# A change to a kernel

A Trainium2 kernel in raw Bass. Each change is traced through the code before it is run; then its result is given, and at the end why.

## The inputs

From the reference program:

~~~python
kernel_name = 'mk_gnn_resnorm_d4_gnn_r8_f0e264'
~~~

The reference program's inputs, by name, type and shape:

~~~text
x: float32 [1024, 512]
src: int32 [17408]
dst: int32 [17408]
edge_attr_32: float32 [17408, 32]
edge_attr_4: float32 [17408, 4]
edge_weight: float32 [17408]
L0_gnn_W_gcn: float32 [2, 512, 512]
L0_gnn_b_gcn: float32 [2, 512]
L0_gnn_W_mlp: float32 [2, 512, 512]
L0_gnn_b_mlp: float32 [2, 512]
L1_gnn_Ws: float32 [8, 512, 64]
L1_gnn_Wb: float32 [8, 64]
L1_gnn_a_w: float32 [8, 128]
L1_gnn_a_b: float32 [8]
L2_gnn_W_pre0: float32 [128, 128]
L2_gnn_b_pre0: float32 [128]
L2_gnn_W_pre1: float32 [128, 128]
L2_gnn_W_nd0: float32 [128, 128]
L2_gnn_b_nd0: float32 [128]
L2_gnn_W_nd1: float32 [128, 128]
L2_gnn_W_g1: float32 [256, 256]
L2_gnn_b_g1: float32 [256]
L2_gnn_W_g2: float32 [256, 256]
L2_gnn_b_g2: float32 [256]
L2_gnn_W_f1: float32 [32, 32]
L2_gnn_W_f2: float32 [32, 512]
L2_gnn_W_s1: float32 [384, 32]
L2_gnn_W_s2: float32 [32, 512]
L2_gnn_W_o0: float32 [128, 128]
L2_gnn_b_o0: float32 [128]
L2_gnn_W_o1: float32 [128, 128]
L3_gnn_wc: float32 [512, 512]
L3_gnn_wn: float32 [512, 512]
L3_gnn_bias: float32 [512]
~~~

## The kernel

This version passes the check below. Parts that the changes do not touch are left out, as marked.

~~~python
from contextlib import ExitStack
import concourse.bass as bass
from concourse import mybir
F32 = mybir.dt.float32
BF16 = mybir.dt.bfloat16
I32 = mybir.dt.int32
I16 = mybir.dt.int16
ALU = mybir.AluOpType
ACT = mybir.ActivationFunctionType
AX = mybir.AxisListType.X
P = 128
N = 1024
NB = N // P
D = 512
FB = D // P
E = 17408
TE = E // P
SUP = 256
TPS = SUP // P
S = E // SUP + NB - 1
T = S * TPS
GT = 8
KEYS = NB * NB
T2 = 200
DG = 4
WIN = 4
REC = 39
R_SH, R_W, R_I, R_J = 32, 36, 37, 38
LAYERS = 2
HEADS, DH = 8, 64
# ... lines 31 to 35 left out
def sbuf(c, name, shape, dtype=F32, stack=None):
    return (stack or c.stack).enter_context(c.nc.sbuf_tensor(name, shape, dtype))
def psum(c, name, shape, stack, dtype=F32):
    return stack.enter_context(c.nc.psum_tensor(name, shape, dtype))
def semaphore(c, name):
    got = c.semaphores.enter_context(c.nc.semaphore(name))
    c.used.append(got)
    return got
# ... lines 44 to 51 left out
def chained(engine, finished):
    count, before, mark, size = [0], [0], [0], [0]
    def chain(instruction):
        instruction.then_inc(finished, 1)
        count[0] += 1
        engine.wait_ge(finished, before[0] + count[0])
    def turn(i, per):
        before[0], mark[0], size[0] = i * per, count[0], per
    def close(turns):
        assert count[0] - mark[0] == size[0], (count[0] - mark[0], size[0])
        before[0], count[0] = 0, mark[0] + turns * size[0]
    return chain, turn, close
def constants(c):
    nc = c.nc
    c.iota_row = sbuf(c, "iota_row", [P, P], BF16)
    c.iota_tile = sbuf(c, "iota_tile", [P, T2])
    c.iota_sup = sbuf(c, "iota_sup", [P, S], F32)
    c.ident = sbuf(c, "ident", [P, P])
    c.before = sbuf(c, "before", [P, P])
    c.ones = sbuf(c, "ones", [P, P])
    c.iota_col = sbuf(c, "iota_col", [P, 1])
    made = semaphore(c, "constants_made")
    with nc.Block() as block:
        @block.gpsimd
        def _(pool):
            chain, _, _ = chained(pool, made)
            chain(nc.gpsimd.iota(c.iota_row[:], [[1, P]], base=0, channel_multiplier=0,
                                 allow_small_or_imprecise_dtypes=True))
            chain(nc.gpsimd.iota(c.iota_tile[:], [[1, T2]], base=0, channel_multiplier=0,
# ... lines 81 to 91 left out
                                          base=0, pattern=[[-1, P]], channel_multiplier=1))
def adjacency(c, j, i, n=1):
    return c.pair[:, j * NB + i:j * NB + i + n, 0, :]
def counts(c, j, i, n=1):
    return c.pair[:, j * NB + i:j * NB + i + n, 1, :]
def order_edges(c):
    nc = c.nc
    loaded, loaded_attr, step, attrs_in, attr32_in, filled, dummy_made = (semaphore(c, n) for n in (
        "edges_loaded", "attributes_loaded", "order_step", "attributes_copied", "attributes_32_loaded",
        "records_filled", "empty_record_made"))
    sums_ready, hot_ready, hot_w_ready, hot_used, perm_ready, weights_there = (semaphore(c, n) for n in (
        "prefix_ready", "places_hot", "weights_hot", "places_hot_used", "sorted_ready", "weights_there"))
    w_turned, w_turned_out, w_ready, w_out = (semaphore(c, "first_" + n) for n in (
        "weights_turned", "weights_turned_out", "weights_multiplied", "weights_out"))
# ... lines 106 to 121 stand in the diff
        in_key = sb("in_key", [P, KEYS, TE], BF16)
        ends_at = sb("ends_at", [P, KEYS + 1])
        count = sb("count", [P, KEYS])
        tiles = sb("tiles", [P, KEYS])
# ... lines 126 to 134 stand in the diff
        hot_high = sb("hot_high", [P, HR, DG, 2, T2])
        zero = zeros[:].bitcast(BF16)[:, 0:2 * T2]
        one = sb("one", [P, 1])
        own_end = sb("own_end", [KEYS, KEYS])
        end_of_key = sb("end_of_key", [KEYS, 1])
        past = sb("past", [KEYS, T2])
        counts_ps = psum(c, "counts_ps", [P, 2, KEYS], stack)
        keys_ps = psum(c, "keys_ps", [P, T2], stack)
        perm_ps = psum(c, "perm_ps", [P, 2 * T2], stack)
        w_ps = [psum(c, f"w_ps{f}", [P, D], stack) for f in range(FB)]
# ... lines 145 to 159 stand in the diff
                    .then_inc(attr32_in, 16)
                sp.dma_start(record[:, :, R_SH:R_SH + 4], c.ins["edge_attr_4"].rearrange("(p t) a -> p t a", p=P)) \
                    .then_inc(attr32_in, 16)
# ... lines 163 to 173 stand in the diff
            @block.scalar
            def _(act):
                act.wait_ge(loaded, 32)
# ... lines 177 to 182 stand in the diff
                    if u % FB == FB - 1:
# ... lines 184 to 201 stand in the diff
                nc.vector.memset(one[:], 1.0).then_inc(zero_made, 1)
                nc.vector.memset(ends_at[:, 0:1], 0.0).then_inc(zero_made, 1)
                chain, _, _ = chained(dve, step)
                dve.wait_ge(loaded, 32)
                dve.wait_ge(zero_made, 3)
                chain(nc.vector.tensor_single_scalar(digit_i[:], ends[:], 7, op=ALU.arith_shift_right))
                chain(nc.vector.tensor_copy(high_f[:], digit_i[:]))
                chain(nc.vector.scalar_tensor_tensor(key[:], high_f[:, 1, :], float(NB), high_f[:, 0, :],
                                                     ALU.mult, ALU.add))
                chain(nc.vector.tensor_tensor(
                    in_key[:], key[:].unsqueeze(1).to_broadcast([P, KEYS, TE]),
                    c.iota_row[:, 0:KEYS].unsqueeze(2).to_broadcast([P, KEYS, TE]), ALU.is_equal))
                chain(nc.vector.tensor_tensor_scan(
                    scratch[:, 0:KEYS * TE], one[:].to_broadcast([P, KEYS * TE]),
                    in_key[:].rearrange("p k t -> p (k t)"), 0.0, ALU.mult, ALU.add))
                chain(nc.vector.tensor_copy(ends_at[:, 1:KEYS + 1], upto[:, :, TE - 1]))
                nc.vector.tensor_tensor(count[:], ends_at[:, 1:KEYS + 1], ends_at[:, 0:KEYS], ALU.subtract) \
                    .then_inc(totals_ready, 1)
                chain(nc.vector.tensor_single_scalar(digit_i[:], ends[:], P - 1, op=ALU.bitwise_and))
                chain(nc.vector.tensor_copy(low_f[:], digit_i[:]))
                nc.vector.tensor_copy(c.i_block[:], high_f[:, 0, :])
                chain(nc.vector.scalar_tensor_tensor(code[:], low_f[:, 0, :], float(P), low_f[:, 1, :], ALU.mult,
                                                     ALU.add))
                chain(nc.vector.tensor_scalar(code[:], code[:], float(P * P), None, ALU.add))
                dve.wait_ge(loaded_attr, 16)
                chain(nc.vector.reciprocal(ratio[:], code[:]))
                nc.vector.tensor_tensor(ratio[:], weight[:], ratio[:], ALU.mult).then_inc(ratio_ready, 1)
                dve.wait_ge(sums_ready, 1)
                chain(nc.vector.tensor_scalar(tiles[:], counts_ps[:, 1, :], float(P - 1), None, ALU.add))
                chain(nc.vector.tensor_copy(tiles_i[:], tiles[:]))
                chain(nc.vector.tensor_single_scalar(tiles_i[:], tiles_i[:], 7, op=ALU.arith_shift_right))
                chain(nc.vector.tensor_copy(tiles[:], tiles_i[:]))
                chain(nc.vector.tensor_scalar(tiles[:], tiles[:], 1.0, None, ALU.max))
                chain(nc.vector.tensor_tensor_scan(tile_end[:], one[:].to_broadcast([P, KEYS]), tiles[:], 0.0,
                                                   ALU.mult, ALU.add))
                chain(nc.vector.tensor_tensor(shift[:], tile_end[:], tiles[:], ALU.subtract))
                chain(nc.vector.tensor_scalar(shift[:], shift[:], float(P), -1.0, ALU.mult, ALU.add))
                chain(nc.vector.tensor_tensor(shift[:], shift[:], counts_ps[:, 0, :], ALU.add))
                chain(nc.vector.tensor_tensor(shift[:], shift[:], ends_at[:, 0:KEYS], ALU.subtract))
                def digits(n):
                    at = slice(n * HALF, n * HALF + HALF)
                    chain(nc.vector.tensor_tensor(upto[:, :, at], upto[:, :, at],
                                                  shift[:].unsqueeze(2).to_broadcast([P, KEYS, HALF]), ALU.add))
                    chain(nc.vector.tensor_tensor(upto[:, :, at], upto[:, :, at], in_key[:, :, at], ALU.mult))
                    nc.vector.tensor_reduce(place[:, at], upto[:, :, at].rearrange("p k t -> p t k"), AX, ALU.add) \
                        .then_inc(placed, 1)
                    dve.wait_ge(placed, n + 1)
                    chain(nc.vector.tensor_copy(whole[:, at], place[:, at]))
                    chain(nc.vector.tensor_single_scalar(part[:, at], whole[:, at], 7, op=ALU.arith_shift_right))
# ... lines 251 to 284 stand in the diff
                    pe.wait_ge(c.first_in if l == 0 else c.gcn_in, 32 if l == 0 else c.gcn_inputs_in)
                    for f in range(FB):
                        if l:
                            pe.wait_ge(w_out, (l - 1) * FB + f + 1)
                        for k in range(FB):
                            last = nc.tensor.transpose(w_ps[f][:, k * P:k * P + P],
                                                       c.w_gcn[:, l, k, f * P:f * P + P], c.ident[:])
                        last.then_inc(w_turned, 1)
                    for f in range(FB):
                        pe.wait_ge(w_turned_out, l * FB + FB)
                        for k in range(FB):
                            last = nc.tensor.matmul(w_ps[f][:], w_t[:, l * FB + k, f * P:f * P + P],
                                                    c.w_mlp[:, l, k, :], start=(k == 0), stop=(k == FB - 1))
                        last.then_inc(w_ready, 1)
                multiply(0)
                pe.wait_ge(totals_ready, 1)
                nc.tensor.matmul(counts_ps[:, 0, :], c.before[:], count[:], start=True, stop=True)
# ... lines 302 to 317 stand in the diff
                nc.tensor.matmul(perm_ps[:], zero[:, 0:P], zero, start=False, stop=True).then_inc(perm_ready, 1)
def lasting_memory(c):
    c.recs = sbuf(c, "recs", [P, T, REC])
    c.i_local = sbuf(c, "i_local", [P, T])
    c.pair = sbuf(c, "pair", [P, KEYS + WIN - 1, 2, P])
    c.numbers = sbuf(c, "numbers", [P, NB])
    c.x = sbuf(c, "x_sb", [P, NB, D])
    c.block_reg = sbuf(c, "block_reg", [P, S], I32)
    c.block_of_sup = sbuf(c, "block_of_sup", [P, S], F32)
    c.place_i = sbuf(c, "place_i", [P, TE], I32)
    c.rows = c.nc.dram_tensor("records", [T * P, REC], F32, kind="Internal").ap()
    c.scattered = c.stack.enter_context(c.nc.semaphore("records_scattered"))
def build_adjacency(c):
    nc = c.nc
    GROUPS = T2 // GT
# ... lines 333 to 358 stand in the diff
                pool.wait_ge(decoded, 1)
                for g in range(GROUPS):
                    t = g * GT
                    if g >= 2:
                        pool.wait_ge(weighted, (g - 1) * GT)
                        pool.wait_ge(built, (g - 1) * GT // WIN)
                    for k in range(BY_VECTOR, GT):
                        nc.gpsimd.tensor_scalar(hot_i[:, g % 2, k, 1, :], c.iota_row[:], il[:, t + k:t + k + 1], None,
# ... lines 367 to 375 stand in the diff
                        act.wait_ge(hot_j_ready, 2 * g + 2)
                    if k >= BY_VECTOR:
                        act.wait_ge(hot_i_ready, g * (GT - BY_VECTOR) + k - BY_VECTOR + 1)
                    nc.scalar.activation(hot_i[:, g % 2, k, 0, :], hot_i[:, g % 2, k, 1, :], ACT.Copy,
                                         scale=c.w_sorted[:, t:t + 1]).then_inc(weighted, 1)
# ... lines 381 to 401 stand in the diff
                        dve.wait_ge(built, (g - 1) * GT // WIN)
                    nc.vector.tensor_tensor(
                        hot_j[:, g % 2, :, :], c.iota_row[:].unsqueeze(1).to_broadcast([P, GT, P]),
                        jl[:, t:t + GT].unsqueeze(2).to_broadcast([P, GT, P]), ALU.is_equal).then_inc(hot_j_ready, 1)
                    if g >= 2:
                        dve.wait_ge(weighted, (g - 1) * GT)
                    nc.vector.tensor_tensor(
                        hot_i[:, g % 2, 0:BY_VECTOR, 1, :], c.iota_row[:].unsqueeze(1).to_broadcast([P, BY_VECTOR, P]),
# ... lines 410 to 416 stand in the diff
                for w in range(WINDOWS):
                    k = ahead_key
                    if w + 1 < WINDOWS:
                        ahead_key = key_of(w + 1)
                    dve.wait_ge(built, w + 1)
                    if w:
                        dve.wait_ge(added, w)
                    to = c.pair[:, bass.ds(k, WIN), :, :]
                    nc.vector.tensor_tensor(to, to, built_ps[w % RING][:], ALU.add).then_inc(added, 1)
# ... lines 426 to 445 stand in the diff
                    flat = to[:].rearrange("p k n i -> p (k n i)")
                    for half in range(2):
                        nc.tensor.matmul(flat[:, half * D:half * D + D], zero[:, 0:P], zero[:], start=True, stop=False)
                    for r in range(WIN):
                        t = w * WIN + r
                        g, k = t // GT, t % GT
                        if k == 0:
                            pe.wait_ge(hot_j_ready, 2 * g + 2)
                        pe.wait_ge(weighted, t + 1)
                        if r == 0:
                            out = to[:, 0:1, :, :]
                        else:
                            out = to[:, bass.ds((word >> (2 * r)) & (WIN - 1), 1), :, :]
                        nc.tensor.matmul(out, hot_j[:, g % 2, k, :], hot_i[:, g % 2, k, :, :], start=False, stop=False)
                    for half in range(2):
                        last = nc.tensor.matmul(flat[:, half * D:half * D + 2], zero[:, 0:P], zero[:, 0:2], start=False,
                                                stop=True)
                    last.then_inc(built, 1)
def layer_norm(c, name, stack):
# ... lines 465 to 468 left out
    measured, variance_ready, root_ready = (
        semaphore(c, f"{what}_{name}") for what in ("blocks_measured", "variance_ready", "roots_ready"))
# ... lines 471 to 475 left out
    def scale(dve, chain, y, out):
# ... lines 477 to 484 left out
        for b in range(NB):
            last = nc.vector.tensor_scalar(out(b), y(b), moments[:, b, 0:1], spread[:, b:b + 1],
                                           ALU.subtract, ALU.mult)
        chain(last)
    return measure, root, scale, measured
def gat_inputs(c):
    stack = c.early_stack
    c.early = sbuf(c, "early_weights", [P, LAYERS * FB * D], F32, stack)
    c.w_mlp = c.early[:].rearrange("p (l f o) -> p l f o", l=LAYERS, f=FB)
# ... lines 494 to 496 left out
    at = (FB + 3) * D
    c.a_b = c.early[:, at:at + HEADS]
    c.offset = c.early[:, at + HEADS:at + 2 * HEADS]
    c.fold = c.early[:, at + 2 * HEADS:at + (2 + 2 * FB) * HEADS].rearrange("p (n f h) -> p n f h", n=2, f=FB)
    c.gat_in = stack.enter_context(c.nc.semaphore("gat_inputs_loaded"))
    c.gat_inputs_in = 16 * (HEADS + 3)
def load_gat_inputs(c, sp):
    for h in range(HEADS):
        sp.dma_start(c.w_s[:, :, h, :], c.ins["L1_gnn_Ws"][h].rearrange("(f p) d -> p f d", p=P)).then_inc(c.gat_in, 16)
    sp.dma_start(c.w_b, c.ins["L1_gnn_Wb"].rearrange("h d -> (h d)").partition_broadcast(P)).then_inc(c.gat_in, 16)
    sp.dma_start(c.a_w, c.ins["L1_gnn_a_w"].partition_broadcast(P)).then_inc(c.gat_in, 16)
    sp.dma_start(c.a_b, c.ins["L1_gnn_a_b"].partition_broadcast(P)).then_inc(c.gat_in, 16)
def gcn_inputs(c):
    stack = c.gcn_stack
    c.w_gcn = sbuf(c, "w_gcn", [P, LAYERS, FB, D], F32, stack)
    c.b_gcn = sbuf(c, "b_gcn", [P, LAYERS, FB], F32, stack)
# ... lines 513 to 518 stand in the diff
    c.first_in = stack.enter_context(c.nc.semaphore("first_weights_loaded"))
    c.gcn_in = stack.enter_context(c.nc.semaphore("gcn_inputs_loaded"))
def load_gcn_weights(c, sp, l, loaded):
    sp.dma_start(c.w_gcn[:, l, :, :], c.ins["L0_gnn_W_gcn"][l].rearrange("(f p) o -> p f o", p=P)) \
        .then_inc(loaded, 16)
    sp.dma_start(c.w_mlp[:, l, :, :], c.ins["L0_gnn_W_mlp"][l].rearrange("(f p) o -> p f o", p=P)) \
        .then_inc(loaded, 16)
def load_gcn_inputs(c, sp):
    for l in range(LAYERS):
        if l:
            load_gcn_weights(c, sp, l, c.gcn_in)
        sp.dma_start(c.b_gcn[:, l, :], c.ins["L0_gnn_b_gcn"][l].rearrange("(f p) -> p f", p=P),
                     allow_slow_non_contiguous=True).then_inc(c.gcn_in, 16)
        sp.dma_start(c.b_mlp[:, l, :], c.ins["L0_gnn_b_mlp"][l].partition_broadcast(P)).then_inc(c.gcn_in, 16)
    sp.dma_start(c.x[:], c.ins["x"].rearrange("(b p) d -> p b d", p=P)).then_inc(c.gcn_in, 16)
    c.gcn_inputs_in = 16 * (4 * LAYERS - 1)
SCATTERED = 96
def scatter_records(c, t0, t1):
    for t in range(t0, t1):
        c.nc.gpsimd.indirect_dma_start(c.rows[:, :], bass.IndirectOffsetOnAxis(ap=c.place_i[:, t:t + 1], axis=0),
                                       c.recs[:, t, :], None).then_inc(c.scattered, 16)
def gcn(c):
    nc = c.nc
    layers = LAYERS
    deg_ready, safe_ready, root_ready, scaled, agg_ready, agg_out, out_ready, step, out_free = (
        semaphore(c, n) for n in ("degree_ready", "degree_safe", "degree_root", "gcn_scaled", "gcn_sums_ready",
                                  "gcn_sums_out", "gcn_out_ready", "gcn_step", "gcn_out_free"))
    degrees_turned = semaphore(c, "degrees_turned")
    again, totals_ready, sums_ready, counts_out, supers_known, places_known = (semaphore(c, n) for n in (
        "records_step", "record_totals", "record_prefix", "record_counts_out", "supers_known", "places_known"))
    with ExitStack() as stack:
        sb = lambda name, shape, dtype=F32: sbuf(c, name, shape, dtype, stack)
# ... lines 551 to 557 left out
        in_block = sb("in_block", [P, NB, TE])
        upto = sb("upto", [P, NB, TE])
        one = sb("one_gcn", [P, 1])
        totals = sb("totals", [P, NB])
        count = sb("count_gcn", [P, 2, NB])
        first = sb("first", [P, NB])
        sups = sb("sups", [P, NB])
        sups_i = sb("sups_i", [P, NB], I32)
        sup_end = sb("sup_end", [P, NB])
        place = sb("place_gcn", [P, TE])
        term = sb("term", [P, 2, TE])
        sup_ge = sb("sup_ge", [P, S])
        measure, root, scale, measured = layer_norm(c, "gcn", stack)
        ps = [psum(c, f"gcn_ps{b}", [P, D], stack) for b in range(4)]
        deg_b = psum(c, "deg_b", [P, N], stack)
        out_ps = [psum(c, f"gcn_out_ps{b}", [P, D], stack) for b in range(2)]
        def find_places(dve, known):
            dve.wait_ge(sums_ready, 1)
            nc.vector.tensor_copy(count[:], ps[3][:, 0:2 * NB].rearrange("p (a b) -> p a b", b=NB)) \
                .then_inc(counts_out, 1)
            dve.wait_ge(counts_out, 1)
            known(nc.vector.tensor_scalar(sups[:], count[:, 1, :], float(SUP - 1), None, ALU.add))
# ... lines 580 to 582 left out
            known(nc.vector.tensor_tensor_scan(sup_end[:], one[:].to_broadcast([P, NB]), sups[:], 0.0, ALU.mult,
                                               ALU.add))
            known(nc.vector.tensor_tensor(first[:], sup_end[:], sups[:], ALU.subtract))
            known(nc.vector.tensor_scalar(first[:], first[:], float(SUP), -1.0, ALU.mult, ALU.add))
            known(nc.vector.tensor_tensor(first[:], first[:], count[:, 0, :], ALU.add))
            for b in range(NB):
                known(nc.vector.scalar_tensor_tensor(term[:, b % 2, :] if b else place[:], upto[:, b, :],
                                                     first[:, b:b + 1], in_block[:, b, :], ALU.add, ALU.mult))
                if b:
                    known(nc.vector.tensor_tensor(place[:], place[:], term[:, b % 2, :], ALU.add))
            nc.vector.tensor_copy(c.place_i[:], place[:]).then_inc(places_known, 1)
# ... lines 594 to 598 left out
        def fold_scores(dve, known):
            dve.wait_ge(c.gat_in, c.gat_inputs_in)
            each = h[:].rearrange("p f (h d) -> p f h d", d=DH)
            for n in (1, 0):
                known(nc.vector.tensor_tensor(
                    each, c.w_s, c.a_w[:, :, n * DH:n * DH + DH].unsqueeze(1).to_broadcast([P, FB, HEADS, DH]),
# ... lines 605 to 611 left out
        with nc.Block() as block:
# ... lines 613 to 648 left out
            def _(act):
                act.wait_ge(safe_ready, 1)
                nc.scalar.activation(root_p[:], root_p[:], ACT.Sqrt).then_inc(root_ready, 1)
                for l in range(layers):
                    for half in range(2):
                        for f in range(FB):
# ... lines 655 to 658 left out
                            nc.scalar.copy(agg[:, f, half * D:half * D + D], ps[u % 4][:]).then_inc(agg_out, 1)
# ... lines 660 to 669 left out
            def _(dve):
# ... lines 671 to 680 left out
                nc.vector.tensor_copy(totals[:], upto[:, :, TE - 1]).then_inc(totals_ready, 1)
# ... lines 682 to 715 left out
def gat(c):
# ... lines 717 to 720 left out
    (turned, turned_out, wx_ready, wx_out, set_up, atleast_made, mask_made, logs_ready, lnready, rows_ready, rows_taken,
     s_stored, step, sloped, topped, probs_ready, probs_turned, probs_out, sums_ready, heads_out, cols_ready, t_ready,
     leaked, records_back) = (semaphore(c, "gat_" + n) for n in (
# ... lines 724 to 726 left out
    turned_by = probs_out, semaphore(c, "gat_probs_out_dve")
# ... lines 728 to 730 left out
    s_arrived = [semaphore(c, f"gat_s_arrived_{h}") for h in range(HEADS)]
    s_rows = c.nc.dram_tensor("s_rows", [HEADS, N], F32, kind="Internal").ap()
    with ExitStack() as outer:
# ... lines 734 to 740 left out
        with ExitStack() as stack, nc.Block() as block:
# ... lines 742 to 783 left out
            def _(act):
                for b in range(NB):
                    act.wait_ge(turned, b + 1)
                    nc.scalar.copy(x_t[:, :, b * P:b * P + P], ps[b % 4][:]).then_inc(turned_out, 1)
                act.wait_ge(rows_ready, 1)
                nc.scalar.copy(s_row[:], row_ps[:].rearrange("h n i -> h (n i)")).then_inc(rows_taken, 1)
# ... lines 790 to 828 left out
        with ExitStack() as stack, nc.Block() as block:
            sb = lambda name, shape, dtype=F32: sbuf(c, name, shape, dtype, stack)
            z = sb("z", [P, ZS, N])
            top = sb("top", [P, TILES])
# ... lines 833 to 842 left out
            def _(sp):
                sp.wait_ge(c.scattered, 16 * TE)
# ... lines 845 to 847 left out
            def _(act):
# ... lines 849 to 862 left out
                def take_turned(n):
# ... lines 864 to 866 left out
                    nc.scalar.copy(prob_t[:, n % PS, :, :], turn_ps[n % 2][:]).then_inc(turned_by[n % HEADS in ON_DVE], 1)
# ... lines 868 to 878 left out
            def _(pe):
# ... lines 880 to 887 left out
                def add_up(n):
# ... lines 889 to 892 left out
                    at = (h % 4) * (DH + 1)
# ... lines 894 to 973 left out
def interaction_nodes(c):
    nc = c.nc
    (loaded, turned, turned_out, step, square_ready, norm_ready, g1_ready, g1_out, act_ready, hid_ready, g2_ready,
     g_ready, xg_ready, p0_ready, p0_out, near_ready, near_out, self_ready, table_ready, stored, exp_ready) = (
        semaphore(c, "node_" + n) for n in (
# ... lines 979 to 981 left out
    f1_cleared, first_part, rest_step = (semaphore(c, "node_" + n) for n in ("f1_cleared", "first_part", "rest_step"))
    numbers_ready, numbers_out = (semaphore(c, "node_" + n) for n in ("numbers_ready", "numbers_out"))
    places_turned, places_out, places_made = (semaphore(c, "places_" + n) for n in ("turned", "out", "made"))
    with ExitStack() as stack, nc.Block() as block:
        sb = lambda name, shape, dtype=F32: sbuf(c, name, shape, dtype, stack)
# ... lines 987 to 1116 left out
        def _(act):
            for n in range(2):
                tiles = min(T, n * P + P) - n * P
                act.wait_ge(places_turned, n + 1)
                nc.scalar.copy(tile_rows[0:tiles, n, :], ps[6 + n][0:tiles, 0:P]).then_inc(places_out, 1)
# ... lines 1122 to 1126 left out
            nc.scalar.copy(c.numbers[:], ps[5][:, 0:NB]).then_inc(numbers_out, 1)
            act.wait_ge(loaded, all_loaded)
            for half in range(2):
                act.wait_ge(p0_ready, half + 1)
                nc.scalar.activation(p0_t[:, half * D:half * D + D], ps[4 + half][:], ACT.Identity,
                                     bias=b_pre[:, 0:1]).then_inc(p0_out, 1)
# ... lines 1133 to 1143 left out
            for b in range(NB):
                act.wait_ge(near_ready, b + 1)
                nc.scalar.copy(near_rows[:, b, :], ps[4 + b % 4][:, 0:X_AT]).then_inc(near_out, 1)
                act.wait_ge(near_out, b + 1)
                nc.scalar.copy(c.near[:, b, 0, :], near_rows[:, b, :]).then_inc(first_part, 1)
            for o in range(2):
                for half in range(2):
                    u = 2 * o + half
                    act.wait_ge(g2_ready, u + 1)
                    nc.scalar.activation(gate[:, o, half * FB:half * FB + FB, :], blocked(ps[u][:]), ACT.Identity,
                                         bias=b_g[:, 1, o:o + 1]).then_inc(g_ready, 1)
# ... lines 1155 to 1192 left out
def interaction_edges(c):
    nc = c.nc
    (hot_t_ready, near_ready, prod_ready, ip_ready, turned, turned_out, hid_ready, soft_step, soft_shifted, filtered,
     filter_out, weights_ready, dots_ready, thirds_ready, firsts_ready, vectors_ready, step, msgs_ready, hot_ready,
     sums_ready, sums_added, sums_cleared, index_made, q_ready) = (semaphore(c, "edge_" + n) for n in (
# ... lines 1198 to 1201 left out
    places_arrived = [semaphore(c, f"places_arrived_{g}") for g in range(3)]
# ... lines 1203 to 1209 left out
    with ExitStack() as stack, nc.Block() as block:
        sb = lambda name, shape, dtype=F32: sbuf(c, name, shape, dtype, stack)
# ... lines 1212 to 1216 left out
        hot = sb("hot", [P, 2, TPS, P])
# ... lines 1218 to 1222 left out
        weight = c.pair[:, NB * FB:(NB + 4) * FB, 0, :].rearrange("p (b k a) v -> p b k a v", b=2, k=TPS)
# ... lines 1224 to 1238 left out
        def _(pool):
# ... lines 1240 to 1263 left out
            def thirds(u):
# ... lines 1265 to 1267 left out
                nc.gpsimd.tensor_tensor(
                    msg[b][:, :, 1:4, :], far[:, r, :, 4 * MUL:].rearrange("p k (m v) -> p k m v", m=3),
                    weight[:, b, :, 2:3, :].to_broadcast([P, TPS, 3, MUL]), ALU.mult).then_inc(thirds_ready, 1)
# ... lines 1271 to 1273 left out
        def _(pe):
# ... lines 1275 to 1313 left out
            def add_first(u):
                pe.wait_ge(hot_ready, u + 1)
# ... lines 1316 to 1331 left out
        def _(act):
            act.wait_ge(sums_cleared, 2)
            nc.scalar.preload_act_table_set("natural_log_exp_and_others")
            def take_turned(u):
# ... lines 1336 to 1338 left out
                nc.scalar.copy(attr_t, attr_ps).then_inc(turned_out, 1)
            def take_hidden(u):
# ... lines 1341 to 1347 left out
                nc.scalar.activation(to, to, ACT.Ln, scale=0.5, bias=half[:, 0:1]).then_inc(soft_step, 1)
            def take_filter(u):
# ... lines 1350 to 1355 left out
                for k in range(TPS):
# ... lines 1357 to 1359 left out
                    nc.scalar.copy(to[:, k, 1, :, :], got[:, k, 1, :, :]).then_inc(filter_out, 1)
            def scale_vectors(u):
                act.wait_ge(ip_ready, u * 2 + 2)
                r = u % UNROLL
                for k in range(TPS):
                    for m in range(3):
                        at = R_SH + 1 + m
# ... lines 1367 to 1370 left out
            def scale_firsts(u):
                act.wait_ge(firsts_ready, u + 1)
                for k in range(TPS):
                    for m in BY_ACT[k]:
                        at = R_SH + 1 + m
# ... lines 1376 to 1380 left out
        def _(dve):
# ... lines 1382 to 1391 left out
            def one_hot(u):
# ... lines 1393 to 1397 left out
                last.then_inc(hot_ready, 1)
# ... lines 1399 to 1420 left out
            def messages(u):
# ... lines 1422 to 1426 left out
                nc.vector.tensor_tensor(
                    of[:, :, ADDED:RAW + 1:RAW - ADDED, :],
                    far[:, r, :, 3 * MUL:4 * MUL].unsqueeze(2).to_broadcast([P, TPS, 2, MUL]),
                    weight[:, u % 2, :, 0:2, :], ALU.mult).then_inc(firsts_ready, 1)
                dve.wait_ge(dots_ready, u + 1)
                nc.vector.tensor_tensor(scaled(0), scaled(0), scaled(1), ALU.add).then_inc(step, 1)
                dve.wait_ge(step, u * 2 + 1)
                nc.vector.tensor_tensor(scaled(0), scaled(0), scaled(2), ALU.add).then_inc(step, 1)
                dve.wait_ge(thirds_ready, u + 1)
                dve.wait_ge(firsts_ready, u + 1)
                for k in range(TPS):
                    for m in BY_DVE[k]:
                        at = R_SH + 1 + m
# ... lines 1440 to 1442 left out
                dve.wait_ge(step, u * 2 + 2)
# ... lines 1444 to 1454 left out
def interaction_out(c):
    nc = c.nc
    own_added, turned, turned_out, out_ready, step = (semaphore(c, "inter_out_" + n) for n in (
# ... lines 1458 to 1507 left out
def graph_conv(c):
    nc = c.nc
    (loaded, scaled, turned, turned_out, agg_ready, agg_out, biased, out_ready, out_taken, measured, settled, padded,
     rooted, normed, stored) = (semaphore(c, "conv_" + n) for n in (
         "loaded", "rows_scaled", "turned", "turned_out", "sums_ready", "sums_out", "biased", "out_ready", "out_taken",
         "measured", "moments_ready", "variance_ready", "root_ready", "normed", "stored"))
    inverted = semaphore(c, "conv_inverted")
    with ExitStack() as stack, nc.Block() as block:
        sb = lambda name, shape, dtype=F32: sbuf(c, name, shape, dtype, stack)
        w_c = sb("w_c", [P, FB, D])
        w_n = sb("w_n", [P, FB, D])
        bias = sb("bias", [P, D])
# ... lines 1520 to 1531 left out
        def _(sp):
            for to, name in ((w_c, "L3_gnn_wc"), (w_n, "L3_gnn_wn")):
                sp.dma_start(to[:], c.ins[name].rearrange("(f p) o -> p f o", p=P)).then_inc(loaded, 16)
            sp.dma_start(bias[:], c.ins["L3_gnn_bias"].partition_broadcast(P)).then_inc(loaded, 16)
# ... lines 1536 to 1574 left out
        def _(act):
            for u in range(2 * FB):
                half, f = u // FB, u % FB
                act.wait_ge(agg_ready, u + 1)
                nc.scalar.copy(agg_t[:, f, half * D:half * D + D], agg_ps[u % 3][:]).then_inc(agg_out, 1)
                act.wait_ge(turned, u + 1)
                nc.scalar.copy(x_t[:, :, u * P:u * P + P], turn_ps[u % 2][:]).then_inc(turned_out, 1)
# ... lines 1582 to 1585 left out
        def _(dve):
# ... lines 1587 to 1597 left out
            for b in range(NB):
                nc.vector.tensor_tensor(c.x[:, b, :], c.x[:, b, :], bias[:], ALU.add).then_inc(biased, 1)
# ... lines 1600 to 1617 left out
def build_program(nc, ins, out):
    with ExitStack() as stack:
        c = Core()
        c.nc, c.stack, c.semaphores, c.used = nc, stack, ExitStack(), []
        c.ins, c.out = ins, out
        c.gathered = [stack.enter_context(nc.semaphore(f"gathered_{g}")) for g in range(UNROLL * TPS)]
# ... lines 1624 to 1660 left out
~~~

## The check

Each version is built for the chip and then run in the instruction-level simulator with its race detector on. The run must end, and the outputs must be finite and agree with the reference within bounds. A version can fail by a data race, a semaphore race, a deadlock, NaN or inf, wrong values, a read of memory that it has not written, or a refusal by the build. The simulator fills memory that was never written with NaN and refuses most reads of bytes that still belong to an earlier tile.

## Change 1, to the kernel above

~~~diff
--- before.py
+++ after.py
@@ -106,16 +106,22 @@
     totals_ready, zero_made, ratio_ready, placed, cleared, past_ready, keys_ready, low_ready = (
         semaphore(c, n) for n in ("totals_ready", "zero_made", "ratio_ready", "edges_placed", "matrices_cleared",
                                   "tiles_past", "keys_of_tiles", "low_digits_hot"))
+    spots_made, pairs_made, pairs_cleared, pairs_sent, pairs_back, wide, bias_made, bias_out, key_step = (
+        semaphore(c, n) for n in ("spots_made", "pairs_made", "pairs_cleared", "pairs_sent", "pairs_back",
+                                  "biases_wide", "biases_multiplied", "biases_out", "key_step"))
+    sorted_pairs = nc.dram_tensor("sorted_pairs", [P * T2, 2], F32, kind="Internal").ap()
     HR = 3
     with ExitStack() as stack:
         sb = lambda name, shape, dtype=F32: sbuf(c, name, shape, dtype, stack)
         ends = sb("ends", [P, 2, TE], I32)
         weight = sb("weight", [P, TE])
         dummy = sb("empty_record", [P, REC])
-        zeros = sb("zeros", [P, 2 * P])
-        digit_i = sb("digit_i", [P, 2, TE], I32)
-        high_f = sb("high_f", [P, 2, TE])
-        low_f = sb("low_f", [P, 2, TE])
+        zeros = sb("zeros", [P, 2 * T2])
+        pairs = sb("pairs", [P, TE, 2])
+        spot = sb("spot", [P, TE], I32)
+        pairs_in = sb("pairs_in", [P, T2, 2])
+        ahead = sb("keys_ahead", [P, T2 // WIN, WIN])
+        slots_f = sb("slots_f", [P, T2 // WIN])
         key = sb("key", [P, TE], BF16)
         code = sb("code", [P, TE])
         ratio = sb("ratio", [P, TE])
@@ -126,9 +132,6 @@
         tiles_i = sb("tiles_i", [P, KEYS], I32)
         tile_end = sb("tile_end", [P, KEYS])
         shift = sb("shift", [P, KEYS])
-        place = sb("place", [P, TE])
-        whole = sb("whole", [P, TE], I32)
-        part = sb("part", [P, TE], I32)
         high = sb("high", [P, TE])
         low = sb("low", [P, TE])
         hot_low = sb("hot_low", [P, HR, DG, P])
@@ -145,15 +148,27 @@
         scratch = c.pair[:, 0:KEYS, :, :].rearrange("p k n i -> p (k n i)")
         upto = scratch[:, 0:KEYS * TE].rearrange("p (k t) -> p k t", t=TE)
         w_t = scratch[:, KEYS * TE:KEYS * TE + LAYERS * FB * D].rearrange("p (u o) -> p u o", o=D)
+        free = scratch[:, KEYS * TE + LAYERS * FB * D:]
+        b_wide = free[:, 0:LAYERS * FB * P].rearrange("p (l k i) -> p l k i", l=LAYERS, k=FB)
+        digit_i, high_f, low_f = (free[:, LAYERS * FB * P + n * 2 * TE:LAYERS * FB * P + (n + 1) * 2 * TE]
+                                  .rearrange("p (e t) -> p e t", e=2) for n in range(3))
+        place, whole, part = (free[:, LAYERS * FB * P + (6 + n) * TE:LAYERS * FB * P + (7 + n) * TE] for n in range(3))
+        digit_i, whole, part = digit_i.bitcast(I32), whole.bitcast(I32), part.bitcast(I32)
         record = c.recs[:, 0:TE, :]
         HALF = TE // 2
         GROUPS = TE // DG
+        BY_PE = (9, 10)
+        groups = [n * HALF // DG + g for n in range(2) for g in range(BY_PE[n])]
+        sent = [range(n * HALF + BY_PE[n] * DG, n * HALF + HALF) for n in range(2)]
+        SENT = sum(len(tiles) for tiles in sent)
         with nc.Block() as block:
             @block.sync
             def _(sp):
                 sp.dma_start(ends[:, 0, :], c.ins["src"].rearrange("(p t) -> p t", p=P)).then_inc(loaded, 16)
                 sp.dma_start(ends[:, 1, :], c.ins["dst"].rearrange("(p t) -> p t", p=P)).then_inc(loaded, 16)
                 sp.dma_start(weight[:], c.ins["edge_weight"].rearrange("(p t) -> p t", p=P)).then_inc(loaded_attr, 16)
+                sp.wait_ge(zero_made, 1)
+                sp.dma_start(sorted_pairs.rearrange("(p t) n -> p (t n)", p=P), zeros[:]).then_inc(pairs_cleared, 16)
                 load_gcn_weights(c, sp, 0, c.first_in)
                 load_gcn_inputs(c, sp)
                 sp.dma_start(record[:, :, 0:32], c.ins["edge_attr_32"].rearrange("(p t) a -> p t a", p=P)) \
@@ -163,11 +178,14 @@
                 sp.wait_ge(dummy_made, 2)
                 sp.dma_start(c.rows.rearrange("(t p) r -> p t r", p=P), dummy[:].unsqueeze(1).to_broadcast([P, T, REC])) \
                     .then_inc(filled, 16)
-                sp.wait_ge(zero_made, 1)
-                sp.wait_ge(placed, 2)
-                sp.wait_ge(w_out, LAYERS * FB)
+                sp.wait_ge(spots_made, 2)
+                sp.wait_ge(bias_made, LAYERS)
                 sp.dma_start(c.pair[:].rearrange("p k n i -> p k (n i)"),
-                             zeros[:].unsqueeze(1).to_broadcast([P, KEYS + WIN - 1, 2 * P])).then_inc(cleared, 16)
+                             zeros[:, 0:2 * P].unsqueeze(1).to_broadcast([P, KEYS + WIN - 1, 2 * P])) \
+                    .then_inc(cleared, 16)
+                sp.wait_ge(pairs_sent, 16 * SENT)
+                sp.dma_start(pairs_in[:].rearrange("p t n -> p (t n)"), sorted_pairs.rearrange("(p t) n -> p (t n)", p=P)) \
+                    .then_inc(pairs_back, 16)
                 sp.wait_ge(attr32_in, 32)
                 sp.wait_ge(filled, 16)
                 sp.wait_ge(cleared, 16)
@@ -177,6 +195,7 @@
                 nc.scalar.copy(record[:, :, R_I:R_I + 2], ends[:].rearrange("p e t -> p t e")).then_inc(attrs_in, 1)
                 act.wait_ge(loaded_attr, 16)
                 nc.scalar.copy(record[:, :, R_W], weight[:]).then_inc(attrs_in, 1)
+                nc.scalar.copy(pairs[:, :, 1], weight[:]).then_inc(pairs_made, 1)
                 for u in range(LAYERS * FB):
                     act.wait_ge(w_turned, u + 1)
                     nc.scalar.copy(w_t[:, u, :], w_ps[u % FB][:]).then_inc(w_turned_out, 1)
@@ -184,18 +203,32 @@
                         for v in range(u - FB + 1, u + 1):
                             act.wait_ge(w_ready, v + 1)
                             nc.scalar.copy(c.w_gcn[:, v // FB, v % FB, :], w_ps[v % FB][:]).then_inc(w_out, 1)
-                act.wait_ge(ratio_ready, 1)
-                for g in range(GROUPS):
+                    if u == FB - 1:
+                        act.wait_ge(ratio_ready, 1)
+                        nc.scalar.copy(pairs[:, :, 0], code[:]).then_inc(pairs_made, 1)
+                act.wait_ge(c.gcn_in, c.gcn_inputs_in)
+                for l in range(LAYERS):
+                    nc.scalar.copy(b_wide[:, l, :, :], c.b_gcn[:, l, :].unsqueeze(2).to_broadcast([P, FB, P])) \
+                        .then_inc(wide, 1)
+                for n, g in enumerate(groups):
                     for k in range(DG):
                         t = g * DG + k
-                        act.wait_ge(hot_ready, t + 1)
-                        nc.scalar.activation(hot_high[:, g % HR, k, 1, :], hot_high[:, g % HR, k, 0, :], ACT.Copy,
+                        act.wait_ge(hot_ready, n * DG + k + 1)
+                        nc.scalar.activation(hot_high[:, n % HR, k, 1, :], hot_high[:, n % HR, k, 0, :], ACT.Copy,
                                              scale=ratio[:, t:t + 1]).then_inc(hot_w_ready, 1)
             @block.gpsimd
             def _(pool):
                 nc.gpsimd.memset(dummy[:], 0.0).then_inc(dummy_made, 1)
                 pool.wait_ge(dummy_made, 1)
                 nc.gpsimd.memset(dummy[:, R_I:R_I + 1], -1.0).then_inc(dummy_made, 1)
+                pool.wait_ge(pairs_cleared, 16)
+                pool.wait_ge(pairs_made, 2)
+                for n in range(2):
+                    pool.wait_ge(spots_made, n + 1)
+                    for t in sent[n]:
+                        nc.gpsimd.indirect_dma_start(sorted_pairs[:, :],
+                                                     bass.IndirectOffsetOnAxis(ap=spot[:, t:t + 1], axis=0),
+                                                     pairs[:, t, :], None).then_inc(pairs_sent, 16)
             @block.vector
             def _(dve):
                 nc.vector.memset(zeros[:], 0.0).then_inc(zero_made, 1)
@@ -251,34 +284,54 @@
                     chain(nc.vector.tensor_copy(high[:, at], part[:, at]))
                     chain(nc.vector.tensor_single_scalar(part[:, at], whole[:, at], P - 1, op=ALU.bitwise_and))
                     chain(nc.vector.tensor_copy(low[:, at], part[:, at]))
-                def hot(g):
-                    t = g * DG
-                    if g >= HR:
-                        dve.wait_ge(hot_used, g - HR + 1)
+                    nc.vector.scalar_tensor_tensor(spot[:, at], low[:, at], float(T2), high[:, at], ALU.mult, ALU.add) \
+                        .then_inc(spots_made, 1)
+                def hot(n):
+                    t = groups[n] * DG
+                    if n >= HR:
+                        dve.wait_ge(hot_used, n - HR + 1)
                     nc.vector.tensor_tensor(
-                        hot_low[:, g % HR, :, :], c.iota_row[:].unsqueeze(1).to_broadcast([P, DG, P]),
+                        hot_low[:, n % HR, :, :], c.iota_row[:].unsqueeze(1).to_broadcast([P, DG, P]),
                         low[:, t:t + DG].unsqueeze(2).to_broadcast([P, DG, P]), ALU.is_equal).then_inc(low_ready, 1)
                     for k in range(DG):
-                        nc.vector.tensor_scalar(hot_high[:, g % HR, k, 0, :], c.iota_tile[:],
+                        nc.vector.tensor_scalar(hot_high[:, n % HR, k, 0, :], c.iota_tile[:],
                                                 high[:, t + k:t + k + 1], code[:, t + k:t + k + 1],
                                                 ALU.is_equal, ALU.mult).then_inc(hot_ready, 1)
                 digits(0)
-                for g in range(2):
-                    hot(g)
+                for n in range(HR):
+                    hot(n)
                 digits(1)
-                for g in range(2, 6):
-                    hot(g)
+                for n in range(HR, 6):
+                    hot(n)
                 chain(nc.vector.tensor_tensor(own_end[:], c.ident[0:KEYS, 0:KEYS], tile_end[0:KEYS, :], ALU.mult))
                 chain(nc.vector.tensor_reduce(end_of_key[:], own_end[:], AX, ALU.add))
                 nc.vector.tensor_scalar(past[:], c.iota_tile[0:KEYS, :], end_of_key[:, 0:1], None, ALU.is_ge) \
                     .then_inc(past_ready, 1)
-                for g in range(6, GROUPS):
-                    hot(g)
+                for n in range(6, len(groups) - 2):
+                    hot(n)
                 dve.wait_ge(keys_ready, 1)
-                chain(nc.vector.tensor_scalar(c.key_of_tile[:], keys_ps[:], float(KEYS - 1), None, ALU.min))
+                keyed, _, _ = chained(dve, key_step)
+                keyed(nc.vector.tensor_scalar(c.key_of_tile[:], keys_ps[:], float(KEYS - 1), None, ALU.min))
+                keys = c.key_of_tile[:].rearrange("p (w r) -> p w r", r=WIN)
+                keyed(nc.vector.tensor_copy(c.first_key[:], keys[:, :, 0]))
+                keyed(nc.vector.tensor_tensor(ahead[:], keys, keys[:, :, 0:1].to_broadcast([P, T2 // WIN, WIN]),
+                                              ALU.subtract))
+                keyed(nc.vector.tensor_copy(slots_f[:], ahead[:, :, WIN - 1]))
+                for r in range(WIN - 2, -1, -1):
+                    keyed(nc.vector.scalar_tensor_tensor(slots_f[:], slots_f[:], float(WIN), ahead[:, :, r], ALU.mult,
+                                                         ALU.add))
+                keyed(nc.vector.tensor_copy(c.slots[:], slots_f[:]))
+                for n in range(len(groups) - 2, len(groups)):
+                    hot(n)
+                for l in range(LAYERS):
+                    dve.wait_ge(bias_made, l + 1)
+                    nc.vector.tensor_tensor(c.bias[:, l, :], w_ps[l][:], c.b_mlp[:, l, :], ALU.add).then_inc(bias_out, 1)
+                dve.wait_ge(bias_out, LAYERS)
+                dve.wait_ge(pairs_back, 16)
                 dve.wait_ge(perm_ready, 1)
-                chain(nc.vector.tensor_copy(c.code_i[:], perm_ps[:, 0:T2]))
-                chain(nc.vector.tensor_copy(c.w_sorted[:], perm_ps[:, T2:2 * T2]))
+                chain(nc.vector.tensor_tensor(c.code[:], perm_ps[:, 0:T2], pairs_in[:, :, 0], ALU.add))
+                chain(nc.vector.tensor_tensor(c.w_sorted[:], perm_ps[:, T2:2 * T2], pairs_in[:, :, 1], ALU.add))
+                chain(nc.vector.tensor_copy(c.code_i[:], c.code[:]))
             @block.tensor
             def _(pe):
                 def multiply(l):
@@ -302,16 +355,23 @@
                 nc.tensor.matmul(counts_ps[:, 1, :], c.ones[:], count[:], start=True, stop=True) \
                     .then_inc(sums_ready, 1)
                 multiply(1)
+                pe.wait_ge(wide, LAYERS)
+                pe.wait_ge(w_out, LAYERS * FB)
+                for l in range(LAYERS):
+                    for k in range(FB):
+                        last = nc.tensor.matmul(w_ps[l][:], b_wide[:, l, k, :], c.w_mlp[:, l, k, :],
+                                                start=(k == 0), stop=(k == FB - 1))
+                    last.then_inc(bias_made, 1)
                 pe.wait_ge(zero_made, 1)
                 nc.tensor.matmul(perm_ps[:], zero[:, 0:P], zero, start=True, stop=False)
-                for g in range(GROUPS):
-                    pe.wait_ge(low_ready, g + 1)
+                for n in range(len(groups)):
+                    pe.wait_ge(low_ready, n + 1)
                     for k in range(DG):
-                        pe.wait_ge(hot_w_ready, g * DG + k + 1)
-                        last = nc.tensor.matmul(perm_ps[:], hot_low[:, g % HR, k, :], hot_high[:, g % HR, k, :, :],
+                        pe.wait_ge(hot_w_ready, n * DG + k + 1)
+                        last = nc.tensor.matmul(perm_ps[:], hot_low[:, n % HR, k, :], hot_high[:, n % HR, k, :, :],
                                                 start=False, stop=False)
                     last.then_inc(hot_used, 1)
-                    if g == 6:
+                    if n == 6:
                         pe.wait_ge(past_ready, 1)
                         nc.tensor.matmul(keys_ps[:], c.ones[0:KEYS, :], past[:], start=True, stop=True) \
                             .then_inc(keys_ready, 1)
@@ -333,26 +393,20 @@
     WINDOWS = T2 // WIN
     RING = 3
     BY_VECTOR = 3
-    step, hot_j_ready, hot_i_ready, weighted, built, added, decoded, wide, bias_ready, packed = (
+    step, hot_j_ready, hot_i_ready, weighted, built, added, decoded, zero_ready = (
         semaphore(c, n) for n in (
             "adjacency_step", "targets_hot", "sources_hot", "sources_weighted", "block_built", "block_added",
-            "codes_split", "biases_wide", "bias_ready", "offsets_packed"))
+            "codes_split", "zero_ready"))
     with ExitStack() as stack:
         sb = lambda name, shape, dtype=F32: sbuf(c, name, shape, dtype, stack)
-        b_wide = sb("b_wide", [P, LAYERS, FB, P])
         il_i = sb("il_i", [P, T2], I32)
         jl_i = sb("jl_i", [P, T2], I32)
         il = sb("il", [P, T2])
         jl = sb("jl", [P, T2])
-        first_key = sb("first_key", [P, WINDOWS], I32)
-        ahead = sb("keys_ahead", [P, WINDOWS, WIN])
-        slots_f = sb("slots_f", [P, WINDOWS])
-        slots = sb("slots", [P, WINDOWS], I32)
         zero = sb("zero_build", [P, D], BF16)
         hot_j = sb("hot_j", [P, 2, GT, P])
         hot_i = sb("hot_i", [P, 2, GT, 2, P])
         built_ps = [psum(c, f"built_ps{b}", [P, WIN, 2, P], stack) for b in range(RING)]
-        bias_ps = [psum(c, f"bias_ps{b}", [P, D], stack) for b in range(LAYERS)]
         with nc.Block() as block:
             @block.gpsimd
             def _(pool):
@@ -367,9 +421,6 @@
                                                 ALU.is_equal).then_inc(hot_i_ready, 1)
             @block.scalar
             def _(act):
-                for l in range(LAYERS):
-                    nc.scalar.copy(b_wide[:, l, :, :], c.b_gcn[:, l, :].unsqueeze(2).to_broadcast([P, FB, P])) \
-                        .then_inc(wide, 1)
                 for t in range(T2):
                     g, k = t // GT, t % GT
                     if k == 0:
@@ -381,21 +432,12 @@
             @block.vector
             def _(dve):
                 chain, _, _ = chained(dve, step)
+                nc.vector.memset(zero[:], 0.0).then_inc(zero_ready, 1)
                 chain(nc.vector.tensor_single_scalar(il_i[:], c.code_i[:], 7, op=ALU.arith_shift_right))
                 chain(nc.vector.tensor_copy(il[:], il_i[:]))
                 nc.vector.tensor_scalar(il[:], il[:], -float(P), None, ALU.add).then_inc(decoded, 1)
                 chain(nc.vector.tensor_single_scalar(jl_i[:], c.code_i[:], P - 1, op=ALU.bitwise_and))
                 chain(nc.vector.tensor_copy(jl[:], jl_i[:]))
-                chain(nc.vector.memset(zero[:], 0.0))
-                keys = c.key_of_tile[:].rearrange("p (w r) -> p w r", r=WIN)
-                chain(nc.vector.tensor_copy(first_key[:], keys[:, :, 0]))
-                chain(nc.vector.tensor_tensor(ahead[:], keys, keys[:, :, 0:1].to_broadcast([P, WINDOWS, WIN]),
-                                              ALU.subtract))
-                chain(nc.vector.tensor_copy(slots_f[:], ahead[:, :, WIN - 1]))
-                for r in range(WIN - 2, -1, -1):
-                    chain(nc.vector.scalar_tensor_tensor(slots_f[:], slots_f[:], float(WIN), ahead[:, :, r], ALU.mult,
-                                                         ALU.add))
-                nc.vector.tensor_copy(slots[:], slots_f[:]).then_inc(packed, 1)
                 def one_hot(g):
                     t = g * GT
                     if g >= 2:
@@ -410,7 +452,7 @@
                         il[:, t:t + BY_VECTOR].unsqueeze(2).to_broadcast([P, BY_VECTOR, P]), ALU.is_equal) \
                         .then_inc(hot_j_ready, 1)
                 def key_of(w):
-                    return dve.value_load(first_key[0:1, w:w + 1], min_val=0, max_val=KEYS - 1)
+                    return dve.value_load(c.first_key[0:1, w:w + 1], min_val=0, max_val=KEYS - 1)
                 one_hot(0)
                 one_hot(1)
                 ahead_key = key_of(0)
@@ -426,20 +468,11 @@
                     done = (w + 1) * WIN
                     if done % GT == 0 and done // GT + 1 < GROUPS:
                         one_hot(done // GT + 1)
-                for l in range(LAYERS):
-                    dve.wait_ge(bias_ready, l + 1)
-                    chain(nc.vector.tensor_tensor(c.bias[:, l, :], bias_ps[l][:], c.b_mlp[:, l, :], ALU.add))
             @block.tensor
             def _(pe):
-                pe.wait_ge(wide, LAYERS)
-                for l in range(LAYERS):
-                    for k in range(FB):
-                        last = nc.tensor.matmul(bias_ps[l][:], b_wide[:, l, k, :], c.w_mlp[:, l, k, :],
-                                                start=(k == 0), stop=(k == FB - 1))
-                    last.then_inc(bias_ready, 1)
-                pe.wait_ge(packed, 1)
+                pe.wait_ge(zero_ready, 1)
                 for w in range(WINDOWS):
-                    word = pe.value_load(slots[0:1, w:w + 1], min_val=0, max_val=WIN ** WIN - 1)
+                    word = pe.value_load(c.slots[0:1, w:w + 1], min_val=0, max_val=WIN ** WIN - 1)
                     if w >= RING:
                         pe.wait_ge(added, w - RING + 1)
                     to = built_ps[w % RING]
@@ -513,6 +546,9 @@
     c.b_mlp = sbuf(c, "b_mlp", [P, LAYERS, D], F32, stack)
     c.bias = sbuf(c, "bias_gcn", [P, LAYERS, D], F32, stack)
     c.code_i = sbuf(c, "code_i", [P, T2], I32, stack)
+    c.code = sbuf(c, "code_sorted", [P, T2], F32, stack)
+    c.first_key = sbuf(c, "first_key", [P, T2 // WIN], I32, stack)
+    c.slots = sbuf(c, "slots", [P, T2 // WIN], I32, stack)
     c.i_block = sbuf(c, "i_block", [P, TE], F32, stack)
     c.key_of_tile = sbuf(c, "key_of_tile", [P, T2], F32, stack)
     c.w_sorted = sbuf(c, "w_sorted", [P, T2], F32, stack)
~~~

### Trace

1. Hunks in order.
- Nine semaphores and DRAM `sorted_pairs` [25600, 2]. `zeros` grows to [P, 400]. New `pairs`, `spot`, `pairs_in`, `ahead`, `slots_f`.
- `digit_i`, `high_f`, `low_f`, `place`, `whole`, `part` and `b_wide` become views of the tail of `c.pair`.
- `BY_PE`, `groups`, `sent`, `SENT` split the tiles between PE and DMA.
- SP clears `sorted_pairs`, clears `c.pair` on new waits, reads the pairs back.
- ACT fills `pairs` and `b_wide`, then walks `groups`. Pool scatters. DVE makes `spot`, keys, slots, bias and sums. PE does the bias matmuls in `w_ps`.
- `build_adjacency` loses the bias and slot work. `c.code`, `c.first_key`, `c.slots` join the gcn stack.

2. Views. `scratch` holds 64·256 = 16384 words. `upto` takes 64·136 = 8704 and `w_t` takes 4096, so `free` starts at 12800 with 3584 words. `b_wide` takes 0..1023, the three [P,2,136] views 1024..1839, the last three 1840..2247. Nothing overlaps. The `I32` bitcasts keep the 4-byte size, so shapes hold.

3. Split. HALF = 68, 17 groups per half. `groups` is 0..8 and 17..26, 19 in all, so tiles 0..35 and 68..107. `sent` is 36..67 and 108..135, 32 + 28 = 60. Together 76 + 60 = 136 = TE, no tile twice or missing.

4. Does the destination agree with the matmul? PE puts an edge at partition `low`, column `high`. `spot` is `low*T2 + high`, and `"(p t) n -> p (t n)"` with p=P reads row p·200+t back to partition p, column t. It agrees. The maximum is 25599, exact in fp32 and in bounds. `pairs` holds code and weight; the matmul gives code and code·ratio = weight. Each slot is filled by one path and zero on the other, so the two ADDs are right. Each ADD takes only one PSUM input.

5. DRAM ordering. The clear reads 400 words of `zeros`, [128, 400] against [128, 400], after `zero_made` 1, which is the `zeros` memset, first on DVE. Pool waits `pairs_cleared` 16 and `pairs_made` 2, then `spots_made` n+1. The Trainium skill's DMA page says only the full completion semaphore orders dependent DMAs. SP waits `16 * SENT` = 960, the total of all 60, so partial counts cannot satisfy it. Scatter rows are distinct places. DVE reads `pairs_in` after `pairs_back` 16, from a single DMA.

6. Are `pairs` written in time? ACT writes column 1 after `loaded_attr` 16 and column 0 after `ratio_ready` 1. `code` is last written by a chained op before the reciprocal. Both copies increment `pairs_made`, in ACT order. Closed.

7. The `c.pair` clear is the risky one: `placed`, `w_out` and `zero_made` waits go away there. Who still reads scratch?
- `upto`, `place`, `whole`, `part`: last read in `digits(1)`, followed by the `spot` op whose increment makes `spots_made` 2. `high` and `low` are separate tiles, and `hot` touches no scratch.
- `high_f` is read by the unchained `tensor_copy(c.i_block...)`. Many later DVE ops with waits follow before `spots_made` 2, and the skill's tensor page calls VectorE strict FIFO. The copy is done before a later op on that queue completes.
- `w_t` is read by PE in `multiply`; `b_wide` by the bias matmuls. `bias_made` 2 follows on PE, whose matmuls complete in program order, and PE passed `w_out` 8 before. So the removed `w_out` wait is implied.
- `zero_made` is waited earlier on the same SP queue.
All closed by `sp.wait_ge(spots_made, 2)` and `sp.wait_ge(bias_made, LAYERS)`.

8. Bias. ACT waits all of `gcn_in`, writes `b_wide`, `wide` reaches 2. PE waits `wide` 2 and `w_out` 8, so ACT's reads of `w_ps[0]` and `w_ps[1]` are finished before `start=True` overwrites them. DVE adds after `bias_made` l+1; `c.b_mlp` has arrived through the chain `gcn_in` → ACT → `wide` → PE → `bias_made`. Does DVE's read meet PE in a bank? `w_ps[l]` is [P, 512] fp32, a whole 2 KiB bank. With l=0 PE may be in `perm_ps`, another bank.

9. Deadlock search. SP issues the `sorted_pairs` clear and all gcn loads before waiting for `spots_made`. ACT at u=3 has already copied the first four `w_out`, then waits `ratio_ready`; DVE reaches it without `sums_ready` and without ACT's later work. PE's `multiply(1)` then proceeds. DVE's `sums_ready` needs `multiply(0)` and `totals_ready`, both earlier. PE's `wide` needs ACT past u=7, which needs `w_ready` 8, issued in `multiply(1)` before that wait. No circle.

10. Hot ring. Trips n = 0, 1, 2 fill slots 0..2 with no wait, before `digits(1)`; groups 0..2 lie in the finished half. n=3 waits `hot_used` 1. n=9 is group 17, tile 68, after `digits(1)`. n=18 waits `hot_used` 16, slot 0, last used by n=15. ACT waits `n*DG+k+1`, ending at 76 = 19·4, as DVE gives. PE at n=6 needs `past_ready`, given after hot(5), and hot(6) follows without `keys_ready`. DVE waits `keys_ready` after hot(16), which needs `hot_used` 14; PE reaches it through n=6. Then hot(17) and hot(18). It terminates.

11. Keys. Each op is chained through `key_step` with its own count, so every RAW has a wait. `keys_ps` is read while PE may still write `perm_ps`; its placement is unchanged, and the removed order also left DVE's read unordered against later perm matmuls. `c.first_key` and `c.slots` are complete before DVE enters the next block.

12. `build_adjacency`. PE replaced `packed` by `zero_ready`. Is `c.slots` ready for PE's `value_load`? `zero_ready` comes from a DVE memset after all keyed waits in DVE program order, so it orders both `zero` and `c.slots`. The memset sits beside `il_i` ops without sharing bytes. `il` is unchained, but the chained `jl_i` and `jl` complete behind it before `one_hot`. No wait remains on `wide`, `bias_ready` or `packed`. `c.bias` was finished by `dve.wait_ge(bias_out, LAYERS)`.

13. Legality and space. `spot` is an fp32 computation written to an I32 tile; `scalar_tensor_tensor` already writes a different dtype in `key` (BF16), and the values are whole. Pool touches only SBUF and DRAM. `zero` takes 400 of 800 bf16. Order-phase SBUF adds 4808 bytes, removes 4896, plus 1200 in the gcn stack: net about 1.1 KiB. The whole total cannot be formed from the printed lines. PSUM shrinks in the build phase.

14. Weighing. No certain fault appeared. The riskiest access is the DMA clear of `c.pair` over the new views, closed by the `spots_made` and `bias_made` waits; second is the scatter and read-back, closed by `pairs_cleared` 16 and `pairs_sent` 960. Residual risk is SBUF space in the gcn stack and the integer output of `spot`. The forecast is a pass.

Verdict before the run: it passes the check (chance of passing: 86 in 100).

### Result

The version was refused by the build.

~~~text
AssertionError: ran out of SBUF while allocating tensor own_end (dt.float32[64, 64]); need 256B, have 28B (base=229316, top=229344)
  line 1666, in build_program: order_edges(c)
  line 141, in order_edges: own_end = sb("own_end", [KEYS, KEYS])
  line 115, in <lambda>: sb = lambda name, shape, dtype=F32: sbuf(c, name, shape, dtype, stack)
  line 37, in sbuf: return (stack or c.stack).enter_context(c.nc.sbuf_tensor(name, shape, dtype))
~~~

## Trying a fix

Steps 13 and 14 left this open. Step 13 counts 4808 bytes added, 4896 removed and 1200 new in the gcn stack, so the ordering phase grows by 1112 bytes. The message stops at `own_end`: 256 bytes needed, 28 left (`base=229316`, `top=229344`). Behind it stand `end_of_key` with 4 bytes and `past` with 800, so at least 1060 are needed and at least 1032 are missing. The three lines that add `c.code`, `c.first_key` and `c.slots` tip the balance. A repair has to free at least 1032 bytes for this phase. `ends` holds 1088 and, like `digit_i`, is dead before the clear of `c.pair`; `free` is used only up to word 2248 of 3584. `c.code` spends 800 more, also during `gcn`, on a sum that fits in place in `pairs_in[:, :, 0]`. `pairs` and `pairs_in` cannot move into `free`, because they are used across or after the clear.

~~~diff
--- before.py
+++ after.py
@@ -114,5 +114,4 @@
     with ExitStack() as stack:
         sb = lambda name, shape, dtype=F32: sbuf(c, name, shape, dtype, stack)
-        ends = sb("ends", [P, 2, TE], I32)
         weight = sb("weight", [P, TE])
         dummy = sb("empty_record", [P, REC])
@@ -155,4 +154,6 @@
         place, whole, part = (free[:, LAYERS * FB * P + (6 + n) * TE:LAYERS * FB * P + (7 + n) * TE] for n in range(3))
         digit_i, whole, part = digit_i.bitcast(I32), whole.bitcast(I32), part.bitcast(I32)
+        ends = free[:, LAYERS * FB * P + 9 * TE:LAYERS * FB * P + 11 * TE].rearrange("p (e t) -> p e t", e=2)
+        ends = ends.bitcast(I32)
         record = c.recs[:, 0:TE, :]
         HALF = TE // 2
@@ -181,4 +182,5 @@
                 sp.wait_ge(spots_made, 2)
                 sp.wait_ge(bias_made, LAYERS)
+                sp.wait_ge(attrs_in, 2)
                 sp.dma_start(c.pair[:].rearrange("p k n i -> p k (n i)"),
                              zeros[:, 0:2 * P].unsqueeze(1).to_broadcast([P, KEYS + WIN - 1, 2 * P])) \
@@ -330,7 +332,7 @@
                 dve.wait_ge(pairs_back, 16)
                 dve.wait_ge(perm_ready, 1)
-                chain(nc.vector.tensor_tensor(c.code[:], perm_ps[:, 0:T2], pairs_in[:, :, 0], ALU.add))
+                chain(nc.vector.tensor_tensor(pairs_in[:, :, 0], perm_ps[:, 0:T2], pairs_in[:, :, 0], ALU.add))
                 chain(nc.vector.tensor_tensor(c.w_sorted[:], perm_ps[:, T2:2 * T2], pairs_in[:, :, 1], ALU.add))
-                chain(nc.vector.tensor_copy(c.code_i[:], c.code[:]))
+                chain(nc.vector.tensor_copy(c.code_i[:], pairs_in[:, :, 0]))
             @block.tensor
             def _(pe):
@@ -547,5 +549,4 @@
     c.bias = sbuf(c, "bias_gcn", [P, LAYERS, D], F32, stack)
     c.code_i = sbuf(c, "code_i", [P, T2], I32, stack)
-    c.code = sbuf(c, "code_sorted", [P, T2], F32, stack)
     c.first_key = sbuf(c, "first_key", [P, T2 // WIN], I32, stack)
     c.slots = sbuf(c, "slots", [P, T2 // WIN], I32, stack)
~~~

The patch frees 1888 bytes, so 1916 stand against 1060. `ends` takes words 2248 to 2519 of `free`; its DVE reads end before `spots_made` 2, and `attrs_in` 2 covers its ACT read before the clear. The sum in place touches equal elements. The new risk is the load through a bitcast view. The gcn stack still grows by 400 bytes, and the peak of `gcn` is not printed. The first refusal may also hide a later fault, but a pass is more likely. Chance of passing: 77 in 100.

The patched version stopped with an error in the simulator.

~~~text
RuntimeError: Attempt to update semaphore #145 edge_onehots but it's being used by a software dma
~~~

### A second try, on top of the first

The first fault is gone: the patched version builds, and the run now stops in the simulator on another fault that the refusal hid. The message names semaphore 145, `edge_onehots`, and says that a software DMA uses it. By its prefix it is one of those made in `interaction_edges`. The change takes `pairs_sent` from the helper `semaphore`, which enters it in `c.semaphores`, and increments it from `nc.gpsimd.indirect_dma_start`, a software DMA. Likely the left-out lines free that stack between phases, so that number 145 passes from `pairs_sent` to `edge_onehots`, which is then updated by a compute instruction. The kernel enters `c.scattered`, for the same kind of DMA, in `c.stack`. A repair can keep the number of `pairs_sent` for the whole program; making it beside `c.scattered` also keeps it out of the recycled group.

~~~diff
--- before.py
+++ after.py
@@ -107,6 +107,7 @@
         semaphore(c, n) for n in ("totals_ready", "zero_made", "ratio_ready", "edges_placed", "matrices_cleared",
                                   "tiles_past", "keys_of_tiles", "low_digits_hot"))
-    spots_made, pairs_made, pairs_cleared, pairs_sent, pairs_back, wide, bias_made, bias_out, key_step = (
-        semaphore(c, n) for n in ("spots_made", "pairs_made", "pairs_cleared", "pairs_sent", "pairs_back",
+    pairs_sent = c.pairs_sent
+    spots_made, pairs_made, pairs_cleared, pairs_back, wide, bias_made, bias_out, key_step = (
+        semaphore(c, n) for n in ("spots_made", "pairs_made", "pairs_cleared", "pairs_back",
                                   "biases_wide", "biases_multiplied", "biases_out", "key_step"))
     sorted_pairs = nc.dram_tensor("sorted_pairs", [P * T2, 2], F32, kind="Internal").ap()
@@ -390,4 +391,5 @@
     c.rows = c.nc.dram_tensor("records", [T * P, REC], F32, kind="Internal").ap()
     c.scattered = c.stack.enter_context(c.nc.semaphore("records_scattered"))
+    c.pairs_sent = c.stack.enter_context(c.nc.semaphore("pairs_sent"))
 def build_adjacency(c):
     nc = c.nc
~~~

With its own lasting number, `pairs_sent` is incremented only by the 60 scatters, and no later compute instruction inherits it. Its count still starts at 0 and reaches 960, so the wait of SP is unchanged. The eight names left match eight semaphores. One more number stays taken in the later phases. The rest of the run, from the edge phase to the comparison of values, is still unseen, yet the order phase raised no race. Chance of passing: 85 in 100.

The patched version passed the check.

The run confirms both repairs together; it was not made on a chip. The patch cures the shortage for the check, and `pairs_sent` keeps its number for the whole program. That left-out lines recycle pooled numbers was a guess; the pass fits it. For the second fault the run shows only that the simulator no longer refuses. SP already waits for all 960 counts before the order phase ends, so no scatter's increment is outstanding when a later phase takes the number, and the runs do not show that a chip would go wrong there. Given up are the separate `ends` and `c.code` tiles and one semaphore number in later phases. `sp.wait_ge(attrs_in, 2)` and the in-place sum were not tested alone.

## Why change 1 failed

SBUF tiles whose stacks are open together share one space, so every one of them counts up to the last allocation. The build enforces this, as the message for `own_end` shows. Before the change, by roughly the same difference, the passing kernel reached `own_end` near 228,100 and had about 100 bytes left after `past`.

The second rule is about lifetime. In this check, a compute instruction may not update a semaphore number that a software DMA uses. The simulator's refusal shows it, and the passing run agrees. The kernel before the change followed it where printed: `c.scattered`, for the Pool scatters, comes from `c.stack`, outside the pool that `semaphore` draws on.

On a chip. The build refuses this version, so no program exists and nothing reaches a chip.

The trace in hindsight. Step 13 stopped too soon at "The whole total cannot be formed from the printed lines." Its net of about 1.1 KiB was right, and the exact total is indeed out of reach, but a lower bound is enough, and the forecast of a pass took this much to be free.

The printed tiles up to `one` add up to 2896 for constants, 110168 for lasting memory, 16384 for the early weights, 28752 for the gcn stack and 54364 for `order_edges`: 212564 bytes. The Trainium skill's SBUF page gives 224 KiB active less 16 KiB of descriptor scratch, about 208 KiB. That leaves a few hundred bytes for the 1060 still to come, so the overflow shows even with unprinted tiles counted as nothing. Step 14 then left the space in the gcn stack as residual risk.

Step 5 checked the count of `pairs_sent`, 960, but no step asked from which stack its semaphore came. The printed `c.scattered` offered the comparison.

Step 11 also closed its PSUM question with the order of the passing kernel, which is no proof; the patched version passed with that order unchanged.

To carry over. When a change trades tiles for views in one scope but adds tiles to another scope open at the same time, add up every live SBUF tile in bytes, through the last allocation, against the usable size. A net growth near 1 KiB can exceed what is left. For each new DMA issued from Pool, check also that the number of its semaphore is not handed on to a compute instruction later; making it in the same stack as those the kernel already uses for such DMAs is one way.
